# Moving the last image's closing store to ScalarE's DMA queue, and an earlier slot for the mean matmul on TensorE

A Trainium2 kernel in raw Bass, reviewed for correctness before it was run.

## The reference

~~~python
import numpy as np
import jax
import jax.numpy as jnp
def _softmax(x, axis=-1):
    return jax.nn.softmax(x, axis=axis)
def _gelu(x):
    return jax.nn.gelu(x, approximate=True)
def _silu(x):
    return jax.nn.silu(x)
def _sigmoid(x):
    return jax.nn.sigmoid(x)
def _layernorm(x, axis=-1, eps=1e-05):
    m = jnp.mean(x, axis=axis, keepdims=True)
    v = jnp.var(x, axis=axis, keepdims=True)
    return (x - m) / jnp.sqrt(v + eps)
def _scatter_add(tgt, idx, src, axis=0):
    return tgt.at[idx].add(src)
def _segment_sum(src, seg, n):
    return jax.ops.segment_sum(src, seg, n)
kernel_name = 'mk_conv_preact_d1_conv_nchw256_r2_d849b3'
def setup_inputs(seed: int=0):
    np.random.seed(seed)
    _w = jnp.asarray
    def _rec_inputs():
        import jax
        import jax.numpy as jnp
        _gk = jax.random.key(seed)
        x = -0.0002091 + 1 * jax.random.normal(jax.random.fold_in(_gk, 1), (32, 128, 56, 56), jnp.float32)
        return x
    x = _rec_inputs()
    def _L0_conv_setup():
        import jax, jax.numpy as jnp
        import numpy as np
        THRESHOLD = 0.05
        def _quantize(weight, Wp, Wn):
            max_val = jnp.max(jnp.abs(weight))
            safe_max = jnp.where(max_val > 0, max_val, jnp.ones_like(max_val))
            w_norm = jnp.where(max_val > 0, weight / safe_max, weight)
            delta = THRESHOLD * jnp.max(jnp.abs(w_norm))
            tern = jnp.where(w_norm > delta, 1.0, jnp.where(w_norm < -delta, -1.0, 0.0)).astype(weight.dtype)
            wq = jnp.where(tern > 0, Wp[0] * tern, jnp.where(tern < 0, Wn[0] * tern, tern))
            return wq
        key = jax.random.key(seed)
        k1, k2, k3 = jax.random.split(key, 3)
        x = jax.random.normal(k1, (32, 128, 56, 56), dtype=jnp.float32)
        weight = jax.random.normal(k2, (128, 128, 3, 3), dtype=jnp.float32) * 0.05
        bias = jax.random.normal(k3, (128,), dtype=jnp.float32) * 0.01
        Wp = jnp.ones((1,), dtype=jnp.float32)
        Wn = jnp.ones((1,), dtype=jnp.float32)
        return {'x': x, 'weight': weight, 'bias': bias, 'Wp': Wp, 'Wn': Wn}
    _L0_conv_all = _L0_conv_setup()
    _L0_conv_in = {k: v for k, v in _L0_conv_all.items() if k in ('weight', 'bias', 'Wp', 'Wn')}
    del _L0_conv_all
    return {'x': x, 'L0_conv_weight': _L0_conv_in['weight'], 'L0_conv_bias': _L0_conv_in['bias'], 'L0_conv_Wp': _L0_conv_in['Wp'], 'L0_conv_Wn': _L0_conv_in['Wn']}
def reference(x, L0_conv_weight, L0_conv_bias, L0_conv_Wp, L0_conv_Wn):
    import jax
    import jax.numpy as jnp
    def _L0_conv_ref(x, weight, bias, Wp, Wn):
        import jax, jax.numpy as jnp
        import numpy as np
        THRESHOLD = 0.05
        def _quantize(weight, Wp, Wn):
            max_val = jnp.max(jnp.abs(weight))
            safe_max = jnp.where(max_val > 0, max_val, jnp.ones_like(max_val))
            w_norm = jnp.where(max_val > 0, weight / safe_max, weight)
            delta = THRESHOLD * jnp.max(jnp.abs(w_norm))
            tern = jnp.where(w_norm > delta, 1.0, jnp.where(w_norm < -delta, -1.0, 0.0)).astype(weight.dtype)
            wq = jnp.where(tern > 0, Wp[0] * tern, jnp.where(tern < 0, Wn[0] * tern, tern))
            return wq
        wq = _quantize(weight, Wp, Wn)
        out = jax.lax.conv_general_dilated(x, wq, window_strides=(1, 1), padding=((1, 1), (1, 1)), lhs_dilation=(1, 1), rhs_dilation=(1, 1), dimension_numbers=('NCHW', 'OIHW', 'NCHW'), feature_group_count=1)
        return out + bias[None, :, None, None]
    def _gn(v, G=32, eps=1e-05):
        B_, C_, H_, W_ = v.shape
        g = v.reshape(B_, G, C_ // G, H_, W_)
        m = jnp.mean(g, axis=(2, 3, 4), keepdims=True)
        s = jnp.var(g, axis=(2, 3, 4), keepdims=True)
        return ((g - m) / jnp.sqrt(s + eps)).reshape(v.shape)
    def _ln_c(v, eps=1e-06):
        m = jnp.mean(v, axis=1, keepdims=True)
        s = jnp.var(v, axis=1, keepdims=True)
        return (v - m) / jnp.sqrt(s + eps)
    def _ln_t(v, eps=1e-05):
        m = jnp.mean(v, axis=-1, keepdims=True)
        s = jnp.var(v, axis=-1, keepdims=True)
        return (v - m) / jnp.sqrt(s + eps)
    def _to_tokens(v):
        B_, C_, H_, W_ = v.shape
        return v.reshape(B_, C_, H_ * W_).transpose(0, 2, 1)
    def _from_tokens(t, like):
        B_, C_, H_, W_ = like.shape
        return t.transpose(0, 2, 1).reshape(B_, C_, H_, W_)
    x = x + _L0_conv_ref(_gn(x), L0_conv_weight, L0_conv_bias, L0_conv_Wp, L0_conv_Wn)
    return x
_drawn_inputs = setup_inputs
def setup_inputs(seed=0):
    import zlib
    import numpy as np
    out = dict(_drawn_inputs(seed))
    spreads = {}
    factors = {'L0_conv_bias': 174.019}
    for name, (base, spread) in spreads.items():
        noise = np.random.default_rng([zlib.crc32(name.encode()), seed]).standard_normal(out[name].shape)
        drawn = base * np.exp(spread * noise) if base else spread * noise
        out[name] = jnp.asarray(drawn.astype(out[name].dtype))
    for name, factor in factors.items():
        out[name] = (out[name] * factor).astype(out[name].dtype)
    return out
~~~

## The kernel before

This version passed the check below.

Parts that the change does not touch are left out, as marked.

~~~python
from contextlib import ExitStack
import concourse.bass as bass
from concourse import mybir
P = 128
GROUPS = 32
EPS = 1e-5
THRESHOLD = 0.05
NORM_SCALE = 256.0
X_BUFS = 4
HALVES = 2
C, D, A, B = range(4)
EVEN, ODD = range(2)
BANKS = 4
VAR_COL, MEAN_COL = 510, 511
HI, LO = range(2)
PSUM_BANK = 512
WARM_UP = 6
TURNS = (0.5, -0.5, -1.0)
ALU = mybir.AluOpType
ACT = mybir.ActivationFunctionType
F16 = mybir.dt.float16
F32 = mybir.dt.float32
I32 = mybir.dt.int32
AX_X = mybir.AxisListType.X
def conv_preact_kernel(nc, x, weight, bias, wp, wn, out):
    N_IMG, CH, H, W = x.shape
    TAPS = 3
    PAIRS = H // 2
    ROWS = PAIRS // HALVES
    COLS = ROWS * W
    BANK_ROWS = PAIRS // BANKS
    BANK_COLS = BANK_ROWS * W
    GROUP_N = CH // GROUPS * H * W
    assert CH == P and weight.shape == (P, P, TAPS, TAPS) and PAIRS % HALVES == 0
    assert N_IMG % X_BUFS == 0 and N_IMG >= 2 * X_BUFS
    assert PAIRS % BANKS == 0 and BANK_COLS <= VAR_COL and TAPS * P <= PSUM_BANK
    x_dram = x.rearrange("n c h w -> n c (h w)")
    out_dram = out.rearrange("n c h w -> n c (h w)")
    with ExitStack() as ctx:
        def sb(name, shape, dt=F32):
            return ctx.enter_context(nc.sbuf_tensor(name, shape, dt))
        def sem(name):
            return ctx.enter_context(nc.semaphore(name))
        x_sb = [sb(f"x{b}", [P, H, W]) for b in range(X_BUFS)]
        plane = [sb(f"plane{j}", [P, PAIRS, W]) for j in range(4)]
        parts = sb("parts", [P, 2, 4, 2, PAIRS, W], F16)
        c_sb = sb("c_sb", [P, BANKS, BANK_ROWS, W])
        d_sb = sb("d_sb", [P, BANKS, BANK_ROWS, W])
        y_sb = [sb(f"y{b}", [P, H, W]) for b in range(X_BUFS)]
        junk = sb("junk", [P, H * W], F16)
        w_raw = y_sb[1][:].rearrange("p h w -> p (h w)")[:, 0:P * TAPS * TAPS]
        w_pos = sb("w_pos", [P, P, TAPS, TAPS], F16)
        w_neg = sb("w_neg", [P, P, TAPS, TAPS], F16)
# ... lines 54 to 77 left out
        even_ps = ctx.enter_context(nc.psum_tensor("even_rows", [P, BANKS * PSUM_BANK], F32))
        odd_ps = ctx.enter_context(nc.psum_tensor("odd_rows", [P, BANKS * PSUM_BANK], F32))
        STATS_BANK = (BANKS - 1) * PSUM_BANK
        var_ps = odd_ps[:, STATS_BANK + VAR_COL:STATS_BANK + VAR_COL + 1]
        mean_ps = odd_ps[:, STATS_BANK + MEAN_COL:STATS_BANK + MEAN_COL + 1]
        def product_ps(odd, b0=0, b1=BANKS):
            banks = (odd_ps if odd else even_ps)[:].rearrange("p (b c) -> p b c", c=PSUM_BANK)
            return banks[:, b0:b1, 0:BANK_COLS].rearrange("p b (r w) -> p b r w", w=W)
        x_loaded = [sem(f"x_loaded{b}") for b in range(X_BUFS)]
        last_output_loaded = sem("last_output_loaded")
# ... lines 88 to 122 left out
        d_ready = sem("d_ready")
        even_done = sem("even_done")
        last_residual = sem("last_residual")
        half_residual_added = sem("half_residual_added")
        last_bank_done = sem("last_bank_done")
        last_rows_done = sem("last_rows_done")
        last_rows_stored = sem("last_rows_stored")
        odd_done = sem("odd_done")
        def wait(eng, s, value):
            if not (isinstance(value, int) and value <= 0):
                eng.wait_ge(s, value)
        class Image:
            def __init__(self, q, j):
                self.buf = j % X_BUFS
                self.turn = q + j // X_BUFS
                self.pair = j % 2
                self.q, self.j = q, j
            def count(self, per=1, plus=0):
                return self.q * (per * X_BUFS) + (self.j * per + plus)
            def half(self, h, per=1, plus=0):
                return self.count(HALVES * per, h * per + plus)
        def slots(p, eng, emit, ahead=3):
            q0 = p * N_IMG // X_BUFS
            def edge_slot(k):
                emit(*[Image(q0, k + d) if 0 <= k + d < N_IMG else None for d in range(-1, ahead)])
            for k in range(-1, X_BUFS):
                edge_slot(k)
            with eng.Fori(q0, q0 + N_IMG // X_BUFS - 2) as q:
                for j in range(X_BUFS, 2 * X_BUFS):
                    emit(*[Image(q, j + d) for d in range(-1, ahead)])
            for k in range(N_IMG - X_BUFS, N_IMG + 1):
                edge_slot(k)
        w_max_ps = odd_ps[:, PSUM_BANK:PSUM_BANK + P]
        def turned_ps(j):
            ps, bank = {C: (even_ps, 0), D: (even_ps, 1), A: (odd_ps, 1), B: (odd_ps, 2)}[j]
            return ps[:, bank * PSUM_BANK:bank * PSUM_BANK + TAPS * P]
        def b_slice(img):
            return slice(img.buf, img.buf + 1)
        def part(img, j, which):
            return parts[:, img.pair, j, which]
        def half_rows(t, h):
            return t[:, h * ROWS:(h + 1) * ROWS, :]
        def rows_of(t, h, odd):
            return t[:].rearrange("p (b r o) w -> p b r o w", b=BANKS, o=2)[:, 2 * h:2 * h + 2, :, odd, :]
        block = ctx.enter_context(nc.Block())
        @block.sync
        def _(sp):
            def run(p):
                def half_of(t, h):
                    return t[:, 2 * ROWS * h:2 * ROWS * (h + 1), :].rearrange("p h w -> p (h w)")
                def in_dram(t, img, h):
                    return t[img.count(plus=-p * N_IMG)][:, h * 2 * COLS:(h + 1) * 2 * COLS]
                def residuals(img, h):
                    by_vector = img.buf == X_BUFS - 1 or h == 1 and img.buf == X_BUFS - 2
                    return (img.turn + 1) * 16 - 16 * p * by_vector
                def load(img, h, first=False):
                    loaded = half_x_loaded if first and h == 0 else x_loaded[img.buf]
                    sp.dma_start(half_of(x_sb[img.buf], h), in_dram(x_dram, img, h)).then_inc(loaded, 16)
                def x_free(img):
                    for of in plane_ready + [edges_ready, sumsq_ready]:
                        sp.wait_ge(of, img.count(plus=1 - X_BUFS))
                def store(img, h, by_vector=False):
                    if by_vector:
                        sp.wait_ge(half_residual_added, 1)
                    else:
                        sp.wait_ge(residual_added[img.buf][h], residuals(img, h))
                    sp.dma_start(in_dram(out_dram, img, h), half_of(y_sb[img.buf], h)).then_inc(y_stored[img.buf][h], 16)
                def store_last(img):
                    sp.wait_ge(even_done, img.half(0, 1, 1))
                    sp.wait_ge(odd_done, img.half(0, 1, 1))
                    sp.dma_start(in_dram(out_dram, img, 0), half_of(y_sb[img.buf], 0)).then_inc(y_stored[img.buf][0], 16)
                    y = y_sb[img.buf][:].rearrange("p h w -> p (h w)")
                    to = out_dram[img.count(plus=-p * N_IMG)]
                    cut = 2 * COLS + 2 * BANK_COLS
                    sp.wait_ge(even_done, img.half(1, 1, 1))
                    sp.wait_ge(last_rows_done, p + 1)
                    sp.dma_start(to[:, 2 * COLS:cut], y[:, 2 * COLS:cut]).then_inc(y_stored[img.buf][1], 16)
                    sp.wait_ge(odd_done, img.half(1, 1, 1))
                    sp.dma_start(to[:, cut:], y[:, cut:]).then_inc(last_rows_stored, 16)
                def load_last_output(img):
                    for of in plane_ready + [edges_ready, sumsq_ready]:
                        sp.wait_ge(of, img.count(plus=1))
                    for h in range(HALVES):
                        sp.dma_start(half_of(x_sb[img.buf], h), in_dram(out_dram, img, h)).then_inc(last_output_loaded, 16)
                def emit(prev, now, nxt, far, third, fourth):
                    if nxt and not now:
                        for img in (nxt, far, third, fourth):
                            if img.buf != nxt.buf or img is nxt:
                                if p == 0 and img is far:
                                    sp.wait_ge(w_loaded, 16)
                                load(img, 0, first=img is nxt)
                                load(img, 1, first=img is nxt)
                    if now and fourth:
                        x_free(fourth)
                        load(fourth, 0)
                        load(fourth, 1)
                    if prev and now:
                        store(prev, 0)
                        store(prev, 1, by_vector=p == 0 and not nxt)
                    elif prev:
                        store_last(prev)
                    if p and now and nxt and not far:
                        load_last_output(nxt)
                slots(p, sp, emit, ahead=5)
            def all_stored(p):
                for b in range(X_BUFS):
                    for h in range(HALVES):
                        sp.wait_ge(y_stored[b][h], (p + 1) * N_IMG // X_BUFS * 16)
                sp.wait_ge(last_rows_stored, 16 * (p + 1))
            run(0)
            sp.wait_ge(flag_ready, 1)
            second_pass = sp.value_load(differ[0:1, 0:1], min_val=0, max_val=1)
            all_stored(0)
            with sp.If(second_pass != 0):
                run(1)
                all_stored(1)
        @block.gpsimd
        def _(pool):
            nc.gpsimd.memset(group_mean[:], -1.0 / GROUP_N).then_inc(consts_step, 1)
            nc.gpsimd.memset(ident[:], 0.0).then_inc(consts_step, 1)
            nc.gpsimd.memset(turn[:], 0.0).then_inc(consts_step, 1)
            pool.wait_ge(consts_step, 3)
            per = P // GROUPS
            g = group_mean[:].rearrange("p (g c) -> p g c", c=per)
            nc.gpsimd.affine_select(out=g, in_=g, compare_op=ALU.is_ge, fill=0.0, base=0,
                                    pattern=[[-per, GROUPS], [0, per]], channel_multiplier=1).then_inc(consts_step, 1)
            nc.gpsimd.affine_select(out=ident[:], in_=ident[:], compare_op=ALU.not_equal, fill=1.0, base=0,
                                    pattern=[[-1, P]], channel_multiplier=1).then_inc(consts_ready, 1)
            pool.wait_ge(consts_step, 4)
            nc.gpsimd.affine_select(out=g, in_=g, compare_op=ALU.is_ge, fill=0.0, base=per - 1,
                                    pattern=[[per, GROUPS], [0, per]], channel_multiplier=-1).then_inc(consts_ready, 1)
            for i, by in enumerate(TURNS):
                nc.gpsimd.affine_select(out=turn[:, i], in_=turn[:, i], compare_op=ALU.not_equal, fill=by, base=0,
                                        pattern=[[-1, P]], channel_multiplier=1).then_inc(consts_ready, 1)
            def run(p):
                def difference_b(img):
                    pool.wait_ge(x_loaded[img.buf], img.turn * 32 + 32)
                    wait(pool, lo_ready[B], img.count())
                    pool.wait_ge(lo_ready[C], img.count(plus=1))
                    even = x_sb[img.buf][:, 0:H:2, :]
                    nc.gpsimd.tensor_tensor(plane[B][:, 0:PAIRS - 1, :], even[:, 0:PAIRS - 1, :], even[:, 1:, :],
                                            ALU.subtract).then_inc(plane_ready[B], 1)
                def add_residual(img, h):
                    written = img.half(h, 1, 1)
                    if not isinstance(written, int):
                        written = pool.to_reg(written)
                    pool.wait_ge(consts_ready, 2 + len(TURNS))
                    pool.wait_ge(even_done, written)
                    pool.wait_ge(odd_done, written)
                    y = y_sb[img.buf][:, 2 * ROWS * h:2 * ROWS * (h + 1), :].rearrange("p h w -> p (h w)")
                    of = (out_dram if p else x_dram)[img.count(plus=-p * N_IMG)][:, h * 2 * COLS:(h + 1) * 2 * COLS]
                    pool.dma_start(y, of, accum_op=ALU.add).then_inc(residual_added[img.buf][h], 16)
                def emit(prev, now, nxt, far):
                    if now and nxt:
                        difference_b(nxt)
                    if now and nxt:
                        add_residual(now, 0)
                        if far or p:
                            add_residual(now, 1)
                slots(p, pool, emit)
# ... lines 283 to 287 left out
        def _(act):
# ... lines 289 to 291 left out
            act.dma_start(bias_sb[:], bias.rearrange("(c a) -> c a", a=1)).then_inc(bias_loaded, 16)
            act.wait_ge(zero_ready, 1)
            nc.scalar.activation(root_of_zero[:], no_bias[:], ACT.Sqrt)
            def run(p):
                def copy_c(img):
                    if p == 0:
                        act.wait_ge(scale_ready, 1)
                        act.wait_ge(bias_loaded, 16)
                    act.wait_ge(product_done[C], img.half(HALVES - 1, 1, 1))
                    wait(act, odd_done, img.half(0))
                    nc.scalar.activation(c_sb[:], product_ps(EVEN), ACT.Identity, bias=(no_bias if p else bias_sb)[:, 0:1],
                                         scale=out_scale[:, p, 0:1]).then_inc(c_ready, 1)
                def copy_d(img):
                    act.wait_ge(product_done[D], img.half(HALVES - 1, 1, 1))
                    wait(act, even_done, img.half(0))
                    nc.scalar.activation(d_sb[:], product_ps(ODD), ACT.Identity, bias=(no_bias if p else bias_sb)[:, 0:1],
                                         scale=out_scale[:, p, 1:2]).then_inc(d_ready, 1)
                def make_hi(img, j):
                    act.wait_ge(scale_of_x_ready, img.count(plus=1))
                    act.wait_ge(plane_ready[j], img.count(plus=1))
                    if j in (A, B):
                        act.wait_ge(edges_ready, img.count(plus=1))
                    wait(act, product_done[j], img.count(HALVES, -HALVES))
                    nc.scalar.activation(part(img, j, HI), plane[j][:], ACT.Copy,
                                         scale=norm_scale[:, b_slice(img)]).then_inc(hi_ready[j], 1)
                def sum_x(img):
                    act.wait_ge(x_loaded[img.buf], img.turn * 32 + 32)
                    wait(act, sumsq_ready, img.count())
                    nc.scalar.activation(junk[:], x_sb[img.buf][:].rearrange("p h w -> p (h w)"), ACT.Copy,
                                         accum_out=sums[:, img.buf, 1:2]).then_inc(sum_ready, 1)
                def sum_first_x(img):
                    act.wait_ge(half_x_loaded, 16 * (p + 1))
                    wait(act, sumsq_ready, img.count())
                    halves = [x_sb[img.buf][:, 2 * ROWS * h:2 * ROWS * (h + 1), :].rearrange("p h w -> p (h w)")
                              for h in range(HALVES)]
                    nc.scalar.activation(junk[:, 0:2 * COLS], halves[0], ACT.Copy,
                                         accum_out=first_sum[:]).then_inc(x_loaded[img.buf], 16)
                    act.wait_ge(x_loaded[img.buf], img.turn * 32 + 32)
                    nc.scalar.activation(junk[:, 2 * COLS:4 * COLS], halves[1], ACT.Copy,
                                         accum_out=sums[:, img.buf, 1:2]).then_inc(sum_ready, 1)
                def make_first_hi(img):
                    act.wait_ge(scale_of_x_ready, img.count(plus=1))
                    act.wait_ge(plane_ready[C], img.count(plus=1))
                    wait(act, product_done[C], img.count(HALVES, -HALVES))
                    for h, ready in ((0, half_hi_ready), (1, hi_ready[C])):
                        nc.scalar.activation(half_rows(part(img, C, HI), h), half_rows(plane[C], h), ACT.Copy,
                                             scale=norm_scale[:, b_slice(img)]).then_inc(ready, 1)
                def take_mean(img):
                    act.wait_ge(mean_summed, img.count(plus=1))
                    b = b_slice(img)
                    nc.scalar.activation(neg2mean[:, b], mean_ps, ACT.Copy, scale=2.0)
                    nc.scalar.activation(negmean[:, b], mean_ps, ACT.Copy).then_inc(negmean_ready, 1)
                def edges(img):
                    act.wait_ge(negmean_ready, img.count(plus=1))
                    for j in (A, B):
                        wait(act, lo_ready[j], img.count())
                    xs, bias = x_sb[img.buf], negmean[:, b_slice(img)]
                    nc.scalar.activation(plane[A][:, 0, :], xs[:, 1, :], ACT.Identity, bias=bias)
                    nc.scalar.activation(plane[B][:, PAIRS - 1, :], xs[:, H - 2, :], ACT.Identity,
                                         bias=bias).then_inc(edges_ready, 1)
                def sum_squares(img):
                    act.wait_ge(negmean_ready, img.count(plus=1))
                    act.wait_ge(sum_ready, img.count(plus=1))
                    nc.scalar.activation(junk[:], x_sb[img.buf][:].rearrange("p h w -> p (h w)"), ACT.Square,
                                         bias=negmean[:, b_slice(img)],
                                         accum_out=sums[:, img.buf, 0:1]).then_inc(sumsq_ready, 1)
                def root(img):
                    act.wait_ge(var_ready, img.count(plus=1))
                    nc.scalar.activation(std[:, b_slice(img)], neg_var[:, b_slice(img)], ACT.Sqrt,
                                         scale=-1.0).then_inc(std_ready, 1)
                def emit(prev, now, nxt, far):
                    first_slot, second_slot = not now and not prev, now and not prev
                    if first_slot:
                        sum_first_x(nxt)
                        take_mean(nxt)
                        sum_squares(nxt)
                        edges(nxt)
                        root(nxt)
                        sum_x(far)
                        make_first_hi(nxt)
                        make_hi(nxt, D)
                    if second_slot:
                        take_mean(nxt)
                        sum_squares(nxt)
                        make_hi(now, A)
                        copy_c(now)
                        make_hi(now, B)
                        root(nxt)
                        copy_d(now)
                        make_hi(nxt, C)
                        sum_x(far)
                    elif now:
                        third_slot = prev.j == 0 and prev.q == p * N_IMG // X_BUFS
                        if third_slot:
                            copy_c(now)
                        make_hi(now, A)
                        make_hi(now, B)
                        if nxt:
                            root(nxt)
                        if not third_slot:
                            copy_c(now)
                        if far:
                            sum_x(far)
                        copy_d(now)
                        if nxt:
                            make_hi(nxt, C)
                    if now:
                        if far:
                            take_mean(far)
                        if nxt:
                            make_hi(nxt, D)
                        if far:
                            sum_squares(far)
                        if nxt:
                            edges(nxt)
                slots(p, act, emit)
            run(0)
            act.wait_ge(flag_ready, 1)
            with act.If(act.value_load(differ[0:1, 0:1], min_val=0, max_val=1) != 0):
                for h in range(HALVES):
                    act.wait_ge(y_stored[1][h], N_IMG // X_BUFS * 16)
                act.dma_start(w_raw, weight.rearrange("o i h w -> o (i h w)")).then_inc(w_loaded, 16)
                run(1)
        @block.vector
        def _(dve):
            nc.vector.memset(no_bias[:], 0.0).then_inc(zero_ready, 1)
            steps = [0]
            def step(ins):
                steps[0] += 1
                ins.then_inc(w_step, 1)
                dve.wait_ge(w_step, steps[0])
            pos = w_pos[:].rearrange("p c h w -> p (c h w)")
            neg = w_neg[:].rearrange("p c h w -> p (c h w)")
            col = [w_consts[:, i:i + 1] for i in range(6)]
            def local_max():
                dve.wait_ge(w_loaded, 16)
                nc.vector.tensor_reduce(w_absmax[:], w_raw, AX_X, ALU.max,
                                        apply_absolute_value=True).then_inc(w_max_local, 1)
            def ternary_weights():
                dve.wait_ge(w_max_turned, 1)
                step(nc.vector.tensor_reduce(w_max[:], w_max_ps, AX_X, ALU.max))
                step(nc.vector.tensor_scalar(col[0], w_max[:], 0.0, None, ALU.is_equal))
                step(nc.vector.tensor_tensor(col[1], w_max[:], col[0], ALU.add))
# ... lines 435 to 452 left out
            def run(p):
                def turned_weights(js):
                    for j in js:
                        wait(dve, product_done[j], p * N_IMG * HALVES)
                        dve.wait_ge(w_turned, 4 * p + j + 1)
                        nc.vector.tensor_copy(w_lhsT[:, j].rearrange("p k c -> p (k c)"), turned_ps(j)).then_inc(w_ready, 1)
# ... lines 459 to 511 left out
                def output_rows(img, h, odd):
                    prod, other, ready, done = ((A, d_sb, d_ready, even_done), (B, c_sb, c_ready, odd_done))[odd]
                    dve.wait_ge(product_done[prod], img.half(h, 1, 1))
                    dve.wait_ge(ready, img.count(plus=1))
                    wait(dve, y_stored[img.buf][h], img.turn * 16)
                    nc.vector.scalar_tensor_tensor(rows_of(y_sb[img.buf], h, odd), product_ps(odd, 2 * h, 2 * h + 2),
                                                   out_scale[:, p, 0:1], other[:, 2 * h:2 * h + 2],
                                                   ALU.mult, ALU.add).then_inc(done, 1)
                def add_half_residual(img):
                    dve.wait_ge(x_loaded[img.buf], img.turn * 32 + 32)
                    dve.wait_ge(even_done, img.half(1, 1, 1))
                    dve.wait_ge(odd_done, img.half(1, 1, 1))
                    y, x = [t[img.buf][:, 2 * ROWS:4 * ROWS, :] for t in (y_sb, x_sb)]
                    nc.vector.tensor_tensor(y, y, x, ALU.add).then_inc(half_residual_added, 1)
                def add_last_residual(img, odd):
# ... lines 527 to 529 left out
                    dve.wait_ge(ready, img.count(plus=1))
                    rows = x_sb[img.buf][:].rearrange("p (b r o) w -> p b r o w", b=BANKS, o=2)[:, :, :, odd, :]
                    nc.vector.tensor_tensor(t[:], t[:], rows, ALU.add).then_inc(last_residual, 1)
                def last_output_rows(img, b0, b1, odd, done):
# ... lines 534 to 536 left out
                    else:
                        dve.wait_ge(product_done[prod], img.half(b1 // 2 - 1, 1, 1))
                    dve.wait_ge(last_residual, 2 * p + (1 if odd else 2))
                    wait(dve, y_stored[img.buf][b0 // 2], img.turn * 16)
                    y = y_sb[img.buf][:].rearrange("p (b r o) w -> p b r o w", b=BANKS, o=2)[:, b0:b1, :, odd, :]
                    nc.vector.scalar_tensor_tensor(y, product_ps(odd, b0, b1), out_scale[:, p, 0:1], other[:, b0:b1],
                                                   ALU.mult, ALU.add).then_inc(done, 1)
                def emit(prev, now, nxt, far):
                    first_slot, second_slot = not now and not prev, now and not prev
                    if first_slot:
                        if p == 0:
# ... lines 548 to 557 left out
                        make_first_lo(nxt)
                    if second_slot:
                        turned_weights((A, B))
                        make_lo(now, D)
# ... lines 562 to 574 left out
                    elif now:
                        third_slot = prev.j == 0 and prev.q == p * N_IMG // X_BUFS
                        make_lo(now, D)
                        if third_slot:
# ... lines 579 to 589 left out
                        if nxt:
                            make_a(nxt)
                            make_lo(nxt, C)
                    if now and nxt:
                        for h in range(HALVES):
                            for odd in (EVEN, ODD):
                                output_rows(now, h, odd)
                    elif now:
                        if p == 0:
                            add_half_residual(prev)
                        add_last_residual(now, ODD)
                        add_last_residual(now, EVEN)
                        last_output_rows(now, 0, 2, EVEN, even_done)
                        last_output_rows(now, 2, 4, EVEN, even_done)
                        last_output_rows(now, 0, 2, ODD, odd_done)
                        last_output_rows(now, 2, 3, ODD, last_rows_done)
                        last_output_rows(now, 3, 4, ODD, odd_done)
                slots(p, dve, emit)
            run(0)
# ... lines 609 to 612 left out
        def _(pe):
            def run(p):
# ... lines 615 to 631 left out
                def sum_first_mean(img):
                    pe.wait_ge(sum_ready, img.count(plus=1))
                    nc.tensor.matmul(mean_ps, group_mean[:], first_sum[:], start=True, stop=False)
                    nc.tensor.matmul(mean_ps, group_mean[:], sums[:, img.buf, 1:2], start=False,
                                     stop=True).then_inc(mean_summed, 1)
                def sum_mean(img, start):
                    pe.wait_ge(sum_ready, img.count(plus=1))
                    nc.tensor.matmul(mean_ps, group_mean[:], sums[:, img.buf, 1:2], start=start, stop=True,
                                     skip_group_check=not start).then_inc(mean_summed, 1)
                def sum_var(img, start):
                    pe.wait_ge(sumsq_ready, img.count(plus=1))
                    nc.tensor.matmul(var_ps, group_mean[:], sums[:, img.buf, 0:1], start=start, stop=True,
                                     skip_group_check=not start).then_inc(var_summed, 1)
                def multiply(img, prod, b, done=None):
                    odd = prod in (D, B)
                    for kw, which in ((1, HI), (0, HI), (0, LO), (2, HI), (2, LO), (1, LO)):
                        to, of = max(1 - kw, 0), max(kw - 1, 0)
                        n = W - abs(kw - 1)
                        ins = nc.tensor.matmul(product_ps(odd, b, b + 1)[:, 0, :, to:to + n], w_lhsT[:, prod, kw, :],
                                               part(img, prod, which)[:, b * BANK_ROWS:(b + 1) * BANK_ROWS, of:of + n],
                                               start=(kw, which) == (1, HI) and prod in (C, D), stop=(kw, which) == (1, LO),
                                               skip_group_check=prod in (A, B))
                    if b % 2:
                        ins.then_inc(product_done[prod], 1)
                    elif done:
                        ins.then_inc(done, 1)
                def emit(prev, now, nxt, far):
                    first_slot, second_slot = not now and not prev, now and not prev
                    if first_slot:
                        wait(pe, odd_done, nxt.half(0))
                        wait(pe, even_done, nxt.half(0))
                        if p == 0:
                            turn_max()
                        sum_first_mean(nxt)
                        pe.wait_ge(negmean_ready, nxt.count(plus=1))
                        sum_var(nxt, start=True)
                        turn_weights()
                        warm_up()
                        pe.wait_ge(var_ready, nxt.count(plus=1))
                        sum_mean(far, start=True)
                    if second_slot:
                        pe.wait_ge(w_ready, 4 * p + 2)
                    if now:
                        if second_slot:
                            pe.wait_ge(half_lo_ready, p + 1)
                        else:
                            pe.wait_ge(lo_ready[C], now.count(plus=1))
                        wait(pe, even_done, now.half(0, 1, -1))
                        multiply(now, C, 0)
                        multiply(now, C, 1)
                        if second_slot:
                            pe.wait_ge(lo_ready[C], now.count(plus=1))
                        wait(pe, even_done, now.half(0))
                        multiply(now, C, 2)
                        multiply(now, C, 3)
                        wait(pe, odd_done, now.half(0))
                        if nxt and not second_slot:
                            sum_var(nxt, start=True)
                        pe.wait_ge(lo_ready[D], now.count(plus=1))
                        if second_slot:
                            pe.wait_ge(w_ready, 4 * p + 4)
                        multiply(now, D, 0)
                        multiply(now, D, 1)
                        if second_slot:
                            pe.wait_ge(negmean_ready, nxt.count(plus=1))
                            sum_var(nxt, start=True)
                        multiply(now, D, 2)
                        if nxt:
                            pe.wait_ge(var_ready, nxt.count(plus=1))
                        multiply(now, D, 3)
                        pe.wait_ge(lo_ready[A], now.count(plus=1))
                        pe.wait_ge(c_ready, now.count(plus=1))
                        for b in range(BANKS):
                            multiply(now, A, b)
                        pe.wait_ge(lo_ready[B], now.count(plus=1))
                        pe.wait_ge(d_ready, now.count(plus=1))
                        if far and not second_slot:
                            sum_mean(far, start=False)
                        multiply(now, B, 0)
                        multiply(now, B, 1)
                        multiply(now, B, 2, done=None if nxt else last_bank_done)
                        if second_slot:
                            sum_mean(far, start=False)
                        if far:
                            pe.wait_ge(negmean_ready, far.count(plus=1))
                        multiply(now, B, 3)
                slots(p, pe, emit)
            pe.wait_ge(consts_ready, 2 + len(TURNS))
            run(0)
            pe.wait_ge(flag_ready, 1)
            with pe.If(pe.value_load(differ[0:1, 0:1], min_val=0, max_val=1) != 0):
                run(1)
_INS = ['x', 'L0_conv_weight', 'L0_conv_bias', 'L0_conv_Wp', 'L0_conv_Wn']
def kernel(**inputs):
    import numpy as _np
    import concourse.bacc as _bacc
    from concourse import mybir as _mybir
    from concourse.bass_utils import run_bass_kernel_spmd as _run
    nc = _bacc.Bacc("TRN2", target_bir_lowering=False, num_devices=1)
    arrays, args = {}, []
    for name in _INS:
        a = _np.ascontiguousarray(inputs[name])
        arrays[f"in_{name}_dram"] = a
        args.append(nc.dram_tensor(f"in_{name}_dram", a.shape, _mybir.dt.from_np(a.dtype), kind="ExternalInput").ap())
    shape = inputs['x'].shape
    args.append(nc.dram_tensor("out_0_dram", shape, _mybir.dt.float32, kind="ExternalOutput").ap())
    conv_preact_kernel(nc, *args)
    r = _run(nc, [arrays], core_ids=[0])
    return r.results[0]["out_0_dram"]
~~~

## The change

The change trims the kernel's tail and a TensorE wait. The final bank of rows of the last image is now stored from ScalarE's DMA queue instead of following another store on SP's queue. The group-mean matmul for the image two ahead now issues between the third and fourth banks of product A, so the mean is available sooner and no longer sits at the head of product B.

~~~diff
--- before.py
+++ after.py
@@ -196,10 +196,8 @@
                     cut = 2 * COLS + 2 * BANK_COLS
                     sp.wait_ge(even_done, img.half(1, 1, 1))
                     sp.wait_ge(last_rows_done, p + 1)
                     sp.dma_start(to[:, 2 * COLS:cut], y[:, 2 * COLS:cut]).then_inc(y_stored[img.buf][1], 16)
-                    sp.wait_ge(odd_done, img.half(1, 1, 1))
-                    sp.dma_start(to[:, cut:], y[:, cut:]).then_inc(last_rows_stored, 16)
                 def load_last_output(img):
                     for of in plane_ready + [edges_ready, sumsq_ready]:
                         sp.wait_ge(of, img.count(plus=1))
                     for h in range(HALVES):
@@ -358,10 +356,19 @@
                 def root(img):
                     act.wait_ge(var_ready, img.count(plus=1))
                     nc.scalar.activation(std[:, b_slice(img)], neg_var[:, b_slice(img)], ACT.Sqrt,
                                          scale=-1.0).then_inc(std_ready, 1)
+                def store_last_rows(img):
+                    act.wait_ge(odd_done, img.half(1, 1, 1))
+                    act.wait_ge(even_done, img.half(1, 1, 1))
+                    first = 2 * COLS + 2 * BANK_COLS
+                    y = y_sb[img.buf][:].rearrange("p h w -> p (h w)")
+                    act.dma_start(out_dram[img.count(plus=-p * N_IMG)][:, first:],
+                                  y[:, first:]).then_inc(last_rows_stored, 16)
                 def emit(prev, now, nxt, far):
                     first_slot, second_slot = not now and not prev, now and not prev
+                    if prev and not now:
+                        store_last_rows(prev)
                     if first_slot:
                         sum_first_x(nxt)
                         take_mean(nxt)
                         sum_squares(nxt)
@@ -700,14 +707,16 @@
                             pe.wait_ge(var_ready, nxt.count(plus=1))
                         multiply(now, D, 3)
                         pe.wait_ge(lo_ready[A], now.count(plus=1))
                         pe.wait_ge(c_ready, now.count(plus=1))
-                        for b in range(BANKS):
-                            multiply(now, A, b)
+                        multiply(now, A, 0)
+                        multiply(now, A, 1)
+                        multiply(now, A, 2)
+                        if far and not second_slot:
+                            sum_mean(far, start=False)
+                        multiply(now, A, 3)
                         pe.wait_ge(lo_ready[B], now.count(plus=1))
                         pe.wait_ge(d_ready, now.count(plus=1))
-                        if far and not second_slot:
-                            sum_mean(far, start=False)
                         multiply(now, B, 0)
                         multiply(now, B, 1)
                         multiply(now, B, 2, done=None if nxt else last_bank_done)
                         if second_slot:
~~~

## The check

The check is the build for the chip, then a run in the instruction-level simulator with its race detector on. The run must end, and the outputs must be finite and agree with the reference within bounds. The ways it can end:

A. it passes
B. a data race: two accesses to the same memory (SBUF, PSUM or DRAM) that nothing orders, a PSUM bank conflict among them
C. a semaphore race: a wait that different increments can meet, or an increment or clear that is not ordered with a wait and can change what the wait sees
D. deadlock or hang: instructions wait on each other for ever, whether the build finds the cycle, the simulator stops, or the run times out
E. NaN or inf turns up in an output or on the way
F. wrong values: finite, but they differ from the reference by more than the check allows
G. a read of memory that was never written or still holds another tile's data, or an access out of bounds
H. the build refuses the kernel: no space, an operand or instruction that the hardware rules do not allow, or a check of the builder such as low-precision accumulation
I. the chip stops the program with an error

## The review, before the run

**Store moved to ScalarE.**
- `store_last_rows(prev)` runs only when `prev and not now`, once per pass. The other ACT branches are empty in that slot.
- `first = 2 * COLS + 2 * BANK_COLS` = 1568 + 784 = 2352, the old `cut`. SP still stores 1568:2352, so the two stores are disjoint and together cover the half.
- For the last image both `even_done` and `odd_done` receive two increments. `img.half(1, 1, 1)` equals 2n+2, so the wait covers every writer of bank 3's rows. Safe.
- `last_rows_stored` still gains 16 per pass, and SP waits for `16 * (p + 1)`. Pass 1 depends on SP's loads after `all_stored(0)`, so increments of two passes cannot mix. Safe.
- The index is a Python integer in edge slots, and ACT already issues DMAs.

**Mean matmul: values.** `mean_ps` is column 511 of bank 3 of `odd_ps`. `multiply(now, D, 3)` begins with `start=True` and clears that bank's written bits. It writes columns 0 to 391 only. `sum_mean(far, start=False)` still follows it and therefore overwrites instead of accumulating. `multiply(now, B, 3)` keeps its own set bits. Values are right if nothing collides.

**Mean matmul: deadlock.** It waits on `sum_ready` for `far`. ACT reaches `sum_x(far)` after `copy_c(now)` and without needing A bank 3 of this image. No cycle.

**Mean matmul: bank 3 of `odd_ps`, the place of least trust.** Its other user at this time is `copy_d(now)` on ACT. That reads `product_ps(ODD)`, columns 0 to 391 of all four odd banks, and increments `d_ready`.
- Before the change, `sum_mean(far)` stood below `pe.wait_ge(d_ready, now.count(plus=1))`, so the read had finished.
- Now it stands above that wait, between `multiply(now, A, 2)` and `multiply(now, A, 3)`. Products C and A use `even_ps`, so A itself is harmless, but the mean matmul writes an odd bank.

Other edges that could order the two:
- `c_ready` covers only `copy_c`, which precedes `copy_d` on ACT.
- `lo_ready[A]` should follow from `hi_ready[A]`, also before `copy_d`. The body of `make_lo` is not shown. The visible `d_ready` waits on VectorE are in the output and residual steps.
- `sum_ready` for `far` comes from `sum_x(far)`. In every slot from the third on, ACT's order is `sum_x(far)` and then `copy_d(now)`. The semaphore that releases the matmul fires just before the conflicting read starts.
- `copy_d` waits on `product_done[D]` and the previous image's `even_done`, neither of which follows the mean matmul.

So nothing orders them. They also overlap in time. After `c_ready`, TensorE spends about 3 × 6 × 392 / 2.4 GHz ≈ 2.9 µs on A banks 0 to 2. In an ordinary slot ACT spends about 2.6 µs plus overhead on the 3136 elements of `sum_x`, then starts `copy_d`.

The columns differ, but the Trainium skill's "PSUM — Partial Sum Buffer" says that two engines in the same bank and quadrant collide even at disjoint columns. The kernel keeps that discipline elsewhere: `negmean_ready` before B bank 3 and `var_ready` before D bank 3.

The second slot is unaffected. Its `sum_mean` stays after B bank 2, below `d_ready`, and ACT there runs `copy_d` before `sum_x(far)`. The fault first appears with the second image.

**Other checks.** `take_mean(far)` waits for `mean_summed`. The previous read of `mean_ps` is closed by `negmean_ready` before the earlier B bank 3. No allocation, shape or dtype changes.

The residual doubt is whether the detector compares PSUM by bank or only by bytes.

A 0.13, B 0.80, C 0.02, D 0.02, E 0.005, F 0.01, G 0.005, H 0.005, I 0.005

Forecast: B

## The result

The version failed with a data race.

~~~text
PsumBankConflict: PSUM bank conflict (core 0): PE WRITE(odd_rows) and the earlier Activation READ(odd_rows) both use PSUM bank 7, partitions 0-31, and nothing orders them: the earlier instruction is Activation instruction #39 and engine PE is only synchronized with Activation instructions through #38. Two engines may not access one 2048-byte PSUM bank within the same 32-partition quadrant at the same time, reads included and whether or not their bytes overlap (here partitions 0-127 on Activation and 0-127 on PE): the bank is one single-ported RAM per partition and the hardware does not arbitrate. On trn2 the NEFF runs to completion and NRT reports TRAINIUM_NC_ERROR_TYPE_PSUM_COLLISION (NRT_EXEC_COMPLETED_WITH_ERR, code 1004), a colliding read can return corrupted data and a colliding Activation or DVE write is mostly dropped; measured for every pairing of a PE write, an Activation read or write and a DVE read or write in one block, clean across quadrants and across banks. Order the two with a semaphore wait, or put them on different banks. (neuron-cc's scheduler fences such pairs, in a pass concourse does not run; Tile serializes the accesses to each PSUM bank.)
Prior Instruction I-1105 : ACT Activation wait:S[even_done]>=2 out=[dt.float32@d_sb_set:[[1568, 128], [1, 1568]]] in=[dt.float32@odd_rows_set:[[2048, 128], [512, 4], [1, 392]], dt.float32@bias_sb_set:[[1, 128], [1, 1]], dt.float32@out_scale_set+1:[[4, 128], [1, 1]], 0] func=ActivationFunctionType.Identity  update:S[d_ready]++1
Current Instruction I-3532 :  PE Matmult wait:S[sum_ready]>=4 out=[dt.float32@odd_rows_set+2047:[[2048, 128], [1, 1]]] in=[dt.float32@sums_set+7:[[8, 128], [1, 1]], dt.float32@group_mean_set:[[128, 128], [1, 128]]] start_tensor_calc=False stop_tensor_calc=True tile_size=(128, 128) tile_position=(0, 0)  update:S[mean_summed]++1
~~~

## Why

**The fault.** The diff moves `sum_mean(far, start=False)` from below `pe.wait_ge(d_ready, now.count(plus=1))` to a place between `multiply(now, A, 2)` and `multiply(now, A, 3)`. That wait was what held the mean matmul behind `copy_d(now)`.

**The two accesses.** `copy_d` reads `product_ps(ODD)`, which is columns 0 to 391 of all four banks of `odd_ps`. The message shows this as `[512, 4], [1, 392]`. The mean matmul writes `mean_ps`, which is element 3 × 512 + 511 = 2047 of `odd_ps`, printed as `odd_rows_set+2047`. The columns differ, but both lie in the fourth bank of that tensor and both cover partitions 0-127. The detector works by bank and quadrant, so the access pair counts.

**The trip.**
- The matmul waits for `S[sum_ready]>=4`, which is `img.count(plus=1)` for image 3.
- It reads `sums_set+7`, which is buffer 3, column 1. So `far` is image 3 and `now` is image 1.
- The activation waits for `S[even_done]>=2`. That is `img.half(0)` for image 1, in the first pass.
- This is the third slot, with `prev` at image 0.

**Why nothing orders them.** In the third slot ACT issues `copy_c(now)`, `make_hi` for A and for B, `root(nxt)`, `sum_x(far)` and then `copy_d(now)`. `copy_d` comes directly after `sum_x`, whose completion raises `sum_ready`. PE's wait on `sum_ready` therefore shows it ACT's work up to `sum_x(far)` and no further. The message agrees: `copy_d` is "Activation instruction #39" and PE is synchronized "through #38". Reading #38 as `sum_x` follows from the code order.

`c_ready`, also waited on, belongs to an earlier ACT instruction. No wait in `copy_d` depends on this matmul, so the other direction is open too. The second slot keeps its `sum_mean` below `d_ready` and has no such gap. Every later slot with a `far` has the same order of `sum_x` before `copy_d`, so the gap recurs there.

**Repair.** None is shown. The smallest is to put the two lines `if far and not second_slot:` and `sum_mean(far, start=False)` back below the `d_ready` wait. That is where the version that passed had them. It would cure the fault and not just quiet the checker, because `d_ready` is raised by the completion of the conflicting read. Not run.

Keeping the early place and adding `pe.wait_ge(d_ready, now.count(plus=1))` in front of it would give the same order. It should not deadlock: `copy_d` waits for product D and the previous image's `even_done`, both settled without A bank 3 of this image. Not run.

**Unrelated lines.** `store_last_rows` and the two lines removed from SP's `store_last` do not touch PSUM.

**Not settled.** The report comes at image 1, so it says nothing of the moved store at the end of the pass. Whether any time is left to gain with the mean matmul early but behind `d_ready` is also not shown.

## On a chip

Yes, if the matmul's write falls while `copy_d` is reading the fourth bank: the skill's PSUM page says that a TensorE write and a ScalarE read in one bank and quadrant collide even at disjoint columns, the run ends with status 1004, and the colliding read mostly returns wrong data. Here wrong values could enter `d_sb` and so the output. How often so short a write, one column wide, would meet the read is not shown.

## The review in hindsight

The review was right, in letter and in cause. The deciding step was to ask who else uses the bank that holds `mean_ps`, not who uses column 511. It then compared the position of `sum_mean` with the `d_ready` wait before and after the change. It also tested the edges that could have stood in for that wait, `sum_ready` among them, against ACT's program order, and found that `sum_ready` fires just before `copy_d`. The message bears this out with #39 against #38, and at image 1, which the review had named as the first place.

One flaw is real but did not affect the result. The overlap estimate counts from `c_ready` in "an ordinary slot". The conflict was reported in the third slot, where `copy_c` comes first and two `make_hi` calls, `root` and `sum_x` lie between it and `copy_d`. Nor does the estimate allow for `copy_d` reading the fourth bank last. The timing argument was not needed. The missing edge alone makes the race.

The doubt left at the end, bank or bytes, is answered by the message: "whether or not their bytes overlap".

## What to carry to other kernels

When an instruction moves above a semaphore wait, list everything that the wait was ordering, not only the operands of the instruction next to it. For a PSUM write, look for every other engine's access to the same bank and quadrant, at any column. A semaphore from another engine says nothing of that engine's work after the instruction that raises it, so check on which side of that instruction the conflicting access stands.
